# A change to a kernel

A Trainium2 kernel in raw Bass. Each change is traced through the code before it is run; then its result is given, and at the end why.

## The inputs

From the reference program:

~~~python
kernel_name = 'mk_vit_tower_cls_d1_tok_img512_r4_f48026'
~~~

The reference program's inputs, by name, type and shape:

~~~text
x: float32 [8, 512, 64, 2]
cls_tok: float32 [1, 1, 128]
L0_tok_w1: float32 [64, 8]
L0_tok_w2: float32 [64, 8]
L0_tok_w3: float32 [64, 64]
L0_tok_w4: float32 [64, 8]
L0_tok_w5: float32 [64, 8]
L0_tok_w6: float32 [64, 64]
L0_tok_w7: float32 [64, 8]
L0_tok_w8: float32 [64, 8]
L0_tok_w9: float32 [64, 64]
L0_tok_w10: float32 [64, 8]
L0_tok_w11: float32 [64, 8]
L0_tok_w12: float32 [64, 64]
L0_tok_alpha: float32 [1]
L0_tok_gamma: float32 [1]
L0_attn_Wq: float32 [128, 512]
L0_attn_Wk: float32 [128, 512]
L0_attn_rel_content_bias: float32 [1, 8, 1, 64]
L0_ffn_Wr: float32 [128, 8]
L0_ffn_br: float32 [8]
L0_ffn_W1: float32 [8, 128, 512]
L0_ffn_b1: float32 [8, 512]
L0_ffn_W2: float32 [8, 512, 128]
L0_ffn_b2: float32 [8, 128]
~~~

## The kernel

This version passes the check below. Parts that the changes do not touch are left out, as marked.

~~~python
from contextlib import ExitStack
import numpy as np
import concourse.bass as bass
from concourse import mybir
B, L, C = 8, 512, 64
D = 2 * C
DQ = C // 8
ATT = 4
H, DK = 8, 64
DV = D // H
EX, F = 8, 512
P = 128
LT = L // P
# ... lines 14 to 20 left out
AX_X = mybir.AxisListType.X
ROWS = 32
SHIFT = 3 * DQ
VW = C + 2
C_ID, C_SEL, C_HALF, C_IOTA = 0, P, 3 * P, 4 * P
C_MQ, C_MK, C_ONE, C_NHALF = C_IOTA + EX, C_IOTA + EX + 1, C_IOTA + EX + 2, C_IOTA + EX + 3
C_HOT = C_NHALF + 1
C_W = C_HOT + EX * B
# ... lines 29 to 46 left out
        c[e, C_HOT + e * B:C_HOT + (e + 1) * B] = 1.0
    return c
# ... lines 49 to 65 stand in the diff
        if s[0] in ELEMENT_KINDS:
            out.append(s)
            waiting.append(s)
            if len(waiting) > lag:
                out.append(("use", waiting.pop(0)))
            continue
        needs = {"norm": ("exp",), "mix": ("tanh",), "fin": ("relu",)}.get(s[0], ())
        while any(w[0] in needs for w in waiting):
# ... lines 74 to 90 stand in the diff
            return ctx.enter_context(nc.sbuf_tensor(name, shape, dt))
        def sem(name):
            return ctx.enter_context(nc.semaphore(name))
        con = sb("con", [P, C_W])
        wqk = sb("wqk", [P, 2 * P])
# ... lines 96 to 106 left out
        clsr = sb("clsr", [B, D])
        clsx = sb("clsx", [B, D])
# ... lines 109 to 114 left out
        cc = sb("cc", [P, 24])
        xin = sb("xin", [P, L])
        trnd = sb("trnd", [P, L], F32R)
        kz = sb("kz", [P, ATT, L], F32R)
        qs = sb("qs", [P, L], F32R)
        v1h, v1l = sb("v1h", [P, LT * ATT, VW], F32R), sb("v1l", [P, LT * ATT, VW], F32R)
        nm = sb("nm", [P, LT, P])
# ... lines 122 to 124 left out
        h1, h2 = sb("h1", [P, LT, D]), sb("h2", [P, LT, D])
        x = sb("x", [P, LT, D])
        xT = sb("xT", [P, L])
# ... lines 128 to 132 left out
        tk, tq = sb("tk", [P, L]), sb("tq", [P, L])
        sm = sb("sm", [P, 192])
        mx8 = sb("mx8", [P, LT, 8])
        ix8 = sb("ix8", [P, LT, 8], U32)
        rt = sb("rt", [P, 4, LT, EX])
        cwT = sb("cwT", [EX, L])
        mo = sb("mo", [P, 4, L])
# ... lines 140 to 145 left out
        W = ctx.enter_context(nc.psum_tensor("W", [P, 4, L], F32))
        AC = ctx.enter_context(nc.psum_tensor("AC", [P, 2, L], F32))
        M = ctx.enter_context(nc.psum_tensor("M", [P, L], F32))
        Y = ctx.enter_context(nc.psum_tensor("Y", [P, L], F32))
        ident = con[:, C_ID:C_ID + P]
# ... lines 151 to 153 left out
        hc = x[0:B, 2, :]
# ... lines 155 to 159 left out
        wts_in = [sem(f"wts_in{i}") for i in range(4)]
        wts_hi = sem("wts_hi")
        wts_lo = sem("wts_lo")
        pool_set = sem("pool_set")
        setup_pe, setup_dve, setup_act = sem("setup_pe"), sem("setup_dve"), sem("setup_act")
        xin_ready = sem("xin_ready")
        w_ready = sem("w_ready")
        w_read = [sem("w_read0"), sem("w_read1")]
        m_ready = sem("m_ready")
        m_read = sem("m_read")
# ... lines 170 to 175 stand in the diff
        var_ready = sem("var_ready")
        rstd_ready = sem("rstd_ready")
        x_ready = sem("x_ready")
# ... lines 179 to 183 left out
        logits_ready = sem("logits_ready")
        ex_ready = sem("ex_ready")
        cw_ready = sem("cw_ready")
# ... lines 187 to 195 left out
        tail_pe, tail_act, tail_pool, tail_done = sem("tail_pe"), sem("tail_act"), sem("tail_pool"), sem("tail_done")
        tail_dve, tail_z, tail_t, tail_x = sem("tail_dve"), sem("tail_z"), sem("tail_t"), sem("tail_x")
        tail_dve_l, tail_dve_w, tail_cols = sem("tail_dve_l"), sem("tail_dve_w"), sem("tail_cols")
        credit = [(prod_ready, 2), (acc_added, 2), (out_ready, 1), (fin_ready, 1), (out_done, 16)]
        def wait(eng, s, n, per, k):
            k += sum(c for t, c in credit if t is s)
            if isinstance(n, int):
                if n * per + k > 0:
# ... lines 204 to 212 stand in the diff
            at, k = {}, 0
            for s in steps:
                if takes.get(s[0], 0):
# ... lines 216 to 229 stand in the diff
                return self.e_at[step] % 2
            def wait_full(self, eng, step, j=0):
                wait(eng, w_ready, self.full, NW, self.w0 + self.w_at[step] + j + 1)
            def wait_read(self, eng, step, j=0, before=0):
                k = self.w0 + self.w_at[step] + j
# ... lines 235 to 249 stand in the diff
        nhalf = con[:, C_NHALF:C_NHALF + 1]
        m32 = e[:, 0, :].rearrange("p (h d) -> p h d", h=H)
# ... lines 252 to 254 left out
        def _(sp):
            sp.sem_inc(out_done, 16)
# ... lines 257 to 277 stand in the diff
                        wait(sp, cwd_done, m, 16, 16)
                        apart(sp)
                        wait(sp, prod_ready, m, EX, ex - 1)
                        sp.dma_start(cwb[:, ex % 2, :], cwd[ex:ex + 1, :].partition_broadcast(P)
                                     ).then_inc(cwb_ready[ex % 2], 16)
                    if s[0] == "fin":
                        wait(sp, out_ready, m, 1, 1)
                        if isinstance(m, int):
                            dst = A["out"][m, 1:L + 1, :].rearrange("(t p) d -> p t d", p=P)
# ... lines 287 to 293 stand in the diff
                                wait(sp, cwb_ready[k], m, 8 * EX, 8 * EX)
                        sp.dma_start(cwd, cwT[:]).then_inc(cwd_done, 16)
            rounds(sp, body)
            sp.wait_ge(tail_dve, 1)
            sp.dma_start(A["out"][:, 0, :], x[0:B, 3, :]).then_inc(tail_done, 16)
# ... lines 299 to 302 left out
        def _(pool):
# ... lines 304 to 313 left out
            def split_weights(c):
                pool.wait_ge(wts_hi, c + 1)
                hi, lo = (w1h, w1l) if c < EX else (w2h, w2l)
                g.tensor_tensor(lo[:, c % EX, :], mo[:, c % 4, :], hi[:, c % EX, :], ALU.subtract).then_inc(wts_lo, 1)
            def rstd(n, k):
                wait(pool, var_ready, n, 2, k + 1)
                g.tensor_tensor(sm[:, S_RS:S_RS + LT], sm[:, S_VE:S_VE + LT], nhalf.to_broadcast([P, LT]),
                                ALU.pow).then_inc(rstd_ready, 1)
            def values(n):
# ... lines 323 to 326 left out
                for lo in range(2):
                    for t in range(LT):
                        xv = x[:, t, :].rearrange("p (k q d) -> p k q d", k=2, q=4)
                        v = vz[:, t, :, :].rearrange("p (k q) c -> p k (q c)", k=2)
                        for q in range(4):
                            at = q * P + q * 2 * DV
# ... lines 333 to 338 left out
                        ins.then_inc(vz_ready, 1)
                    else:
# ... lines 341 to 353 stand in the diff
                    if s[0] == "use" and s[1][0] == "relu" and s[1][1] % 2 == 1:
                        ex = s[1][1] // 2
                        wait(pool, prod_ready, r.m, EX, ex + 1)
                        if ex == 0:
                            wait(pool, fin_ready, r.m, 1, 0)
                            apart(pool)
                            g.tensor_copy(acc[:], prod[:, 0, :]).then_inc(acc_added, 1)
                        else:
                            wait(pool, acc_added, r.m, EX, ex)
                            g.tensor_tensor(acc[:], acc[:], prod[:, ex % 2, :], ALU.add).then_inc(acc_added, 1)
# ... lines 364 to 367 left out
        def _(act):
# ... lines 369 to 371 left out
            def split_weights(c):
                act.wait_ge(wts_in[c % 4], 16 * (c // 4 + 1))
                a.copy((w1h if c < EX else w2h)[:, c % EX, :], mo[:, c % 4, :]).then_inc(wts_hi, 1)
            def elements(r, s):
# ... lines 376 to 388 left out
                else:
                    for k in range(2):
                        a.activation(dst[:, k, :], src[:, k, :], ACT.Relu, bias=b1T[:, 2 * i + k:2 * i + k + 1])
                    r.wait_e(act, parts_used, s, 2)
                    for k in range(2):
# ... lines 394 to 409 stand in the diff
                        r.wait_e(act, parts_used, s[1])
# ... lines 411 to 434 stand in the diff
                        h = s[1]
# ... lines 436 to 455 stand in the diff
            act.wait_ge(tail_dve_w, 1)
# ... lines 457 to 463 left out
        def _(dve):
# ... lines 465 to 467 left out
            links = [0]
            def link(ins, n=0, per=0):
# ... lines 470 to 477 stand in the diff
                apart(dve)
                for t in range(tiles):
                    ins = v.bn_aggr(mv[0:rows, 2 * t:2 * t + 2], bn[0:rows, 6 * t:6 * t + 6])
# ... lines 481 to 501 stand in the diff
                link(ins, n, per)
                apart(dve)
                for t in range(T):
# ... lines 505 to 520 stand in the diff
                                      float(DK) ** -0.5, None, ALU.mult)
            v.tensor_copy(u[:], Y[:, 0:H])
# ... lines 523 to 543 left out
            setup_links = links[0]
            def split(r, s):
# ... lines 546 to 548 left out
                if s[0] == "tanh":
                    v.tensor_copy(eh[:, es, :], e[:, es, :]).then_inc(hi_ready, 1)
# ... lines 551 to 561 stand in the diff
                        ex = s[1][1] // 2
# ... lines 563 to 565 left out
                        v.scalar_tensor_tensor(prod[:, ex % 2, :], Y[:], b2T[:, ex:ex + 1], cwb[:, ex % 2, :],
                                               ALU.add, ALU.mult).then_inc(prod_ready, 1)
                    elif s[0] == "fin":
                        wait(dve, fin_ready, m, 1, 1)
                        wait(dve, out_done, m, 16, 0)
                        v.tensor_tensor(outs[:].rearrange("p t d -> p (t d)"), Y[:],
# ... lines 572 to 589 stand in the diff
                        t, pair = divmod(s[1], 2)
# ... lines 591 to 595 left out
                    elif s[0] == "shift":
                        lastmax = ("max", N_MAX - 1)
# ... lines 598 to 606 stand in the diff
                        o = W[:, :, 0:ATT * (C + 1)].rearrange("p t (s k c) -> p t s k c", s=2, k=2)
                        den = sm[:, S_DEN:S_DEN + 16].rearrange("p (t s k) -> p t s k", s=2, k=2)
# ... lines 609 to 614 left out
                        ins = v.tensor_tensor(hv, o[:, :, :, 1, 0:C], den[:, :, :, 1:2].to_broadcast([P, LT, 2, C]),
                                              ALU.mult)
# ... lines 617 to 637 stand in the diff
                        links[0] += 1
                        wait(dve, chain, n, per, links[0])
                        dst = colc[:, n:n + 1] if isinstance(n, int) else colc[:, bass.ds(n, 1)]
                        v.tensor_scalar(dst, sm[:, S_ST:S_ST + 1], sm[:, S_SX:S_SX + 1], None, ALU.add)
                    elif s[0] == "g":
# ... lines 643 to 647 left out
                        v.tensor_tensor(gl[:, h % 2, :], gf[:], gh[:, h % 2, :], ALU.subtract).then_inc(g_ready, 1)
                    elif s[0] == "mix":
                        wait(dve, m_ready, n, NM, MU["mix"])
                        if m is not None:
                            wait(dve, out_ready, m, 1, 1)
# ... lines 653 to 691 stand in the diff
            link(v.tensor_copy(gf[:, 0:EX * FB * B], AC[:, 0, 0:EX * FB * B]))
            link(v.tensor_copy(gh[:, 0, 0:EX * FB * B], gf[:, 0:EX * FB * B]))
            v.tensor_tensor(gl[:, 0, 0:EX * FB * B], gf[:, 0:EX * FB * B], gh[:, 0, 0:EX * FB * B], ALU.subtract
                            ).then_inc(tail_x, 1)
# ... lines 696 to 698 left out
        def _(pe):
            mm, tr = nc.tensor.matmul, nc.tensor.transpose
# ... lines 701 to 728 left out
            def tile(t):
                return slice(t * P, (t + 1) * P)
            def use(r, s):
                kind, i = s
                es = r.eslot(s)
                r.wait_e(pe, parts_ready, s)
# ... lines 735 to 741 stand in the diff
                                    (eh[:, es, el_], el[:, es, el_]), half == 0 and k == 0, half == 1 and k == 1)
                elif kind == "tanh":
                    h, half = divmod(i, 2)
                    if h % 4 == 0 and half == 0:
                        wait(pe, ac_read[h // 4], r.n, 3, 2)
# ... lines 747 to 752 left out
                else:
# ... lines 754 to 757 left out
                    for k in range(2):
                        f, el_ = tile(2 * half + k), slice(k * L, (k + 1) * L)
                        ins = three(Y[:], (w2h[:, ex, f], w2l[:, ex, f]), (eh[:, es, el_], el[:, es, el_]),
# ... lines 761 to 767 stand in the diff
                        use(r, i)
                        continue
                    if kind in W_KINDS:
# ... lines 771 to 780 stand in the diff
                            ins = mm(W[:, 2 * r.slot(s, 1) + t // 2, c0:c0 + ATT * C], xin[:, tile(t)], wv[:],
                                     start=True, stop=True)
                        ins.then_inc(w_ready, 1)
                    elif kind == "max":
# ... lines 785 to 804 stand in the diff
                        ins.then_inc(w_ready, 1)
                    elif kind == "norm":
                        r.wait_read(pe, s, 1, before=1)
                        for k in range(2):
                            wait(pe, ac_read[k], n, 3, 2)
                        for t in range(LT):
                            for at in range(ATT):
                                ins = tr(W[:, t, at * (C + 1):(at + 1) * (C + 1)], ot[0:C + 1, at, tile(t)],
# ... lines 813 to 826 stand in the diff
                        if i == 0:
                            wait(pe, xp_ready, n, 1, 1)
                        wait(pe, m_read, n, NM, MU["g"] + i - 1)
                        three(M[:], (mh[:, i, :], ml[:, i, :]), (xh[:], xl[:]), True, True).then_inc(m_ready, 1)
# ... lines 831 to 838 left out
                    elif kind == "mix":
                        for k in range(2):
                            wait(pe, ac_read[k], n, 3, 3)
                        wait(pe, ck_ready, n, 1, 1)
                        wait(pe, m_read, n, NM, MU["mix"] - 1)
                        for t in range(LT):
                            mm(M[:, tile(t)], AT[:, 0, tile(t)], con[:, C_SEL:C_SEL + P], start=True, stop=False)
# ... lines 846 to 860 stand in the diff
                        ins.then_inc(m_ready, 1)
# ... lines 862 to 884 left out
            tr(M[0:B, 0:P], colc[:], ident).then_inc(tail_pe, 1)
            pe.wait_ge(tail_x, 1)
            tr(M[:, 0:B], clsx[:], ident[0:B, 0:B]).then_inc(tail_pe, 1)
            pe.wait_ge(tail_x, 2)
# ... lines 889 to 896 stand in the diff
                three(W[0:B, ex % 4, :], (xch, xcl), (w1h[:, ex, :], w1l[:, ex, :]), False, True).then_inc(tail_z, 1)
                if ex == 0:
                    pe.wait_ge(tail_dve_w, 1)
                    tr(M[0:EX, 0:B], rt[0:B, 0, 0, :], ident[0:B, 0:B]).then_inc(tail_pe, 1)
# ... lines 901 to 919 left out
    wqk, wv = np.zeros((D, 2 * P), f4), np.zeros((D, ATT * C), f4)
# ... lines 921 to 926 left out
    xT = i["x"].transpose(0, 3, 2, 1).reshape(B, D, L)
    Wq, Wk = i["L0_attn_Wq"], i["L0_attn_Wk"]
    W1, W2, b1, b2 = i["L0_ffn_W1"], i["L0_ffn_W2"], i["L0_ffn_b1"], i["L0_ffn_b2"]
# ... lines 930 to 951 left out
    A = {k: nc.dram_tensor(f"in_{k}", a.shape, F32, kind="ExternalInput").ap() for k, a in arrays.items()}
# ... lines 953 to 956 left out
~~~

## The check

Each version is built for the chip and then run in the instruction-level simulator with its race detector on. The run must end, and the outputs must be finite and agree with the reference within bounds. A version can fail by a data race, a semaphore race, a deadlock, NaN or inf, wrong values, a read of memory that it has not written, or a refusal by the build. The simulator fills memory that was never written with NaN and refuses most reads of bytes that still belong to an earlier tile.

## Change 1, to the kernel above

~~~diff
--- before.py
+++ after.py
@@ -49,17 +49,33 @@
 N_MAX, N_EXP, N_TANH, N_RELU = 2 * LT, 2 * ATT, 2 * H, 2 * EX
 ELEMENT_KINDS = ("exp", "tanh", "relu")
 LAG = 2
-ATTN_LINKS = 27
-def attention_steps():
-    s = [("proj", 0)] + [("max", i) for i in range(N_MAX)] + [("shift", 0)]
-    s += [("exp", i) for i in range(N_EXP)] + [("norm", 0), ("ln1", 0), ("gates", 0)]
-    s += [("g", 0)]
-    for h in range(H):
-        s += [("g", h + 1)] * (h + 1 < H) + [("tanh", 2 * h), ("tanh", 2 * h + 1)]
-    s += [("mix", 0), ("route", 0)]
-    return s
-def expert_steps():
-    return [("relu", i) for i in range(N_RELU)] + [("fin", 0)]
+CHAIN = 26
+def one(*kinds):
+    return [(k, 0) for k in kinds]
+def some(kind, a, b):
+    return [(kind, i) for i in range(a, b)]
+FIRST_HALF = one("proj") + some("max", 0, N_MAX) + one("shift") + some("exp", 0, N_EXP)
+ORDER = (
+    some("relu", 0, 2) + one("norm") + some("relu", 2, 3) + one("ln1") + some("relu", 3, 4) + one("xT")
+    + some("relu", 4, 5) + one("xp", "tk") + some("relu", 5, 6) + one("tq", "g")
+)
+for h_ in range(H):
+    ORDER += [("g", h_ + 1)] * (h_ + 1 < H) + some("tanh", 2 * h_, 2 * h_ + 1)
+    ORDER += some("relu", 6 + 2 * h_, 7 + 2 * h_) if h_ < 5 else []
+    ORDER += one("proj") if h_ == 5 else some("max", h_ - 6, h_ - 5) if h_ > 5 else []
+    ORDER += some("tanh", 2 * h_ + 1, 2 * h_ + 2)
+    ORDER += some("relu", 7 + 2 * h_, 8 + 2 * h_) if h_ < 5 else []
+    ORDER += one("fin") if h_ == 6 else []
+ORDER += (
+    some("max", 2, 3) + one("mix") + some("max", 3, 5) + one("ln2") + some("max", 5, 6) + one("yT")
+    + some("max", 6, 7) + one("yp") + some("max", 7, 8) + one("logits") + one("shift") + one("top2")
+    + some("exp", 0, 3) + one("cwT") + some("exp", 3, N_EXP)
+)
+FIRST_KINDS, EXPERT_KINDS = ("proj", "max", "shift", "exp"), ("relu", "fin")
+NO_EXPERTS = [s for s in ORDER if s[0] not in EXPERT_KINDS]
+NO_FIRST = [s for s in ORDER if s[0] not in FIRST_KINDS]
+EXPERTS = [s for s in ORDER if s[0] in EXPERT_KINDS]
+assert sorted(FIRST_HALF) == sorted(s for s in ORDER if s[0] in FIRST_KINDS) and len(EXPERTS) == N_RELU + 1
 def with_uses(steps, lag):
     out, waiting = [], []
     for s in steps:
@@ -74,17 +90,6 @@
             out.append(("use", waiting.pop(0)))
         out.append(s)
     return out + [("use", w) for w in waiting]
-def merge(a, e):
-    out, k = [], 0
-    for s in a:
-        if s[0] == "mix":
-            out += e[k:]
-            k = len(e)
-        out.append(s)
-        if s[0] in ("max", "tanh", "exp") and s[1] % 2 == 1 and k < len(e):
-            out += e[k:k + 1]
-            k += 1
-    return out
 def build(nc, A):
     with ExitStack() as ctx:
         def sb(name, shape, dt=F32):
@@ -170,6 +175,9 @@
         ac_read = [sem("ac_read0"), sem("ac_read1")]
         hi_ready = sem("hi_ready")
         parts_ready = sem("parts_ready")
+        q_made = sem("q_made")
+        q_ready = sem("q_ready")
+        v1_hi = sem("v1_hi")
         parts_used = sem("parts_used")
         rounded = sem("rounded")
         shift_ready = sem("shift_ready")
@@ -204,9 +212,6 @@
                     eng.wait_ge(s, n * per + k)
             else:
                 eng.wait_ge(s, n * per + k)
-        first = with_uses(attention_steps(), LAG)
-        both = with_uses(merge(attention_steps(), expert_steps()), LAG)
-        last = with_uses(expert_steps(), LAG)
         W_KINDS = {"proj": 2, "max": 1, "norm": 2, "exp": 1, "tanh": 1, "relu": 1}
         E_KINDS = {k: 1 for k in ELEMENT_KINDS}
         def positions(steps, takes):
@@ -216,14 +221,13 @@
                     at[s] = k
                     k += takes[s[0]]
             return at, k
-        (W1, NW1), (E1, NE1) = positions(first, W_KINDS), positions(first, E_KINDS)
-        (W2, NW), (E2, NE) = positions(both, W_KINDS), positions(both, E_KINDS)
-        (W3, _), (E3, _) = positions(last, W_KINDS), positions(last, E_KINDS)
-        assert NW1 % 2 == NW % 2 == NE1 % 2 == NE % 2 == 0
+        (_, NW), (_, NE) = positions(ORDER, W_KINDS), positions(ORDER, E_KINDS)
         class Round:
-            def __init__(self, steps, n, m, w_at, e_at, full, w0, e0):
-                self.steps, self.n, self.m = steps, n, m
-                self.w_at, self.e_at, self.full, self.w0, self.e0 = w_at, e_at, full, w0, e0
+            def __init__(self, steps, n, n1, m, full, w0, e0):
+                self.steps, self.n, self.n1, self.m = with_uses(steps, LAG), n, n1, m
+                (self.w_at, self.w_all), (self.e_at, self.e_all) = positions(steps, W_KINDS), positions(steps, E_KINDS)
+                self.full, self.w0, self.e0 = full, w0, e0
+                assert w0 % 2 == e0 % 2 == NW % 2 == NE % 2 == 0
             def slot(self, step, j=0):
                 return (self.w_at[step] + j) % 2
             def eslot(self, step):
@@ -235,15 +239,23 @@
                 wait(eng, w_read[k % 2], self.full, NW // 2, k // 2 + 1 - before)
             def wait_e(self, eng, s, step, before=0):
                 wait(eng, s, self.full, NE, self.e0 + self.e_at[step] + 1 - before)
+        r0 = Round(FIRST_HALF, None, 0, None, 0, 0, 0)
+        r1 = Round(NO_EXPERTS, 0, 1, None, 0, r0.w_all, r0.e_all)
+        W1, E1 = r0.w_all + r1.w_all, r0.e_all + r1.e_all
+        LOOP = B - 2
+        r8 = Round(NO_FIRST, B - 1, None, B - 2, LOOP, W1, E1)
+        r9 = Round(EXPERTS, None, None, B - 1, LOOP, W1 + r8.w_all, E1 + r8.e_all)
         def rounds(eng, body):
-            body(Round(first, 0, None, W1, E1, 0, 0, 0))
-            with eng.Fori(1, B) as b:
-                body(Round(both, b, b - 1, W2, E2, b - 1, NW1, NE1))
-            body(Round(last, None, B - 1, W3, E3, B - 1, NW1, NE1))
+            body(r0)
+            body(r1)
+            with eng.Fori(1, B - 1) as b:
+                body(Round(ORDER, b, b + 1, b - 1, b - 1, W1, E1))
+            body(r8)
+            body(r9)
         def apart(eng):
             eng.sem_inc(carried, 1)
-        MU = {"q": 1, "qs": 2, "xT": 3, "tk": 4, "tq": 5, "g": 6, "mix": 14, "yT": 15, "logits": 16, "cwT": 17}
-        NM = 17
+        MU = {"xT": 1, "tk": 2, "tq": 3, "g": 4, "mix": 12, "yT": 13, "logits": 14, "cwT": 15}
+        NM = 15
         XC, BK, TCC, CCX, T1, LOGIT = 0, 1, 2, 3, 4, 5
         VAR, RSTD, MV, BN = 8, 9, 10, 12
         S_BN, S_MV, S_VE, S_RS, S_DEN, S_MX, S_SX, S_ST, S_SB, S_R = 0, 24, 32, 36, 48, 64, 80, 81, 82, 96
@@ -257,21 +269,25 @@
             for dst, src in SMALL:
                 sp.dma_start(dst[:], A[src]).then_inc(consts_in, 16)
             sp.dma_start(xin[:], A["xT"][0]).then_inc(xin_ready, 16)
-            for c in range(2 * EX):
+            def load_weights(c):
                 if c >= 4:
                     sp.wait_ge(wts_lo, c - 3)
-                src = A["w1"][:, c, :] if c < EX else A["w2"][:, c - EX, :]
-                sp.dma_start(mo[:, c % 4, :], src).then_inc(wts_in[c % 4], 16)
-            sp.wait_ge(wts_lo, 2 * EX)
+                if c < 2 * EX:
+                    src = A["w1"][:, c, :] if c < EX else A["w2"][:, c - EX, :]
+                    sp.dma_start(mo[:, c % 4, :], src).then_inc(wts_in[c % 4], 16)
+            for c in range(4):
+                load_weights(c)
             def body(r):
-                n, m = r.n, r.m
+                n, n1, m = r.n, r.n1, r.m
                 for s in r.steps:
-                    if s[0] == "proj" and s[1] == 0 and n is not None:
+                    if r is r1 and s[0] == "tanh":
+                        load_weights(s[1] + 4)
+                    if s[0] == "proj":
                         r.wait_full(sp, s, 1)
-                        if isinstance(n, int):
-                            sp.dma_start(xin[:], A["xT"][n + 1]).then_inc(xin_ready, 16)
+                        if isinstance(n1, int):
+                            sp.dma_start(xin[:], A["xT"][n1 + 1]).then_inc(xin_ready, 16)
                         else:
-                            sp.dma_start(xin[:], A["xT"][bass.ds(n + 1, 1)].rearrange("a p n -> p (a n)")
+                            sp.dma_start(xin[:], A["xT"][bass.ds(n1 + 1, 1)].rearrange("a p n -> p (a n)")
                                          ).then_inc(xin_ready, 16)
                     if s[0] == "relu" and s[1] % 2 == 0:
                         ex = s[1] // 2
@@ -287,7 +303,7 @@
                         else:
                             dst = A["out"][bass.ds(m, 1), 1:L + 1, :].rearrange("a (t p) d -> p (a t) d", p=P)
                         sp.dma_start(dst, outs[:]).then_inc(out_done, 16)
-                    if s[0] == "route":
+                    if s[0] == "cwT":
                         wait(sp, m_read, n, NM, MU["cwT"])
                         if m is not None:
                             for k in range(2):
@@ -341,13 +357,12 @@
                         ins.then_inc(vz_hi, 1)
                         wait(pool, vz_hi, n, 1, 1)
             def body(r):
-                wsplit = 0
                 for s in r.steps:
-                    if r.m is None and s[0] in ("max", "tanh") and wsplit < 2 * EX:
-                        split_weights(wsplit)
-                        wsplit += 1
+                    if r is r1 and s[0] == "tanh":
+                        split_weights(s[1])
+                    if s[0] == "norm":
+                        rstd(r.n, 1)
                     if s[0] == "ln1":
-                        rstd(r.n, 1)
                         values(r.n)
                     if s[0] == "mix":
                         rstd(r.n, 2)
@@ -394,16 +409,17 @@
                         ins = a.activation(dh[:, k, :], src[:, k, :], ACT.Relu, bias=b1T[:, 2 * i + k:2 * i + k + 1])
                     ins.then_inc(w_read[slot], 1)
             def body(r):
-                n = r.n
-                wsplit = 0
+                n, n1 = r.n, r.n1
                 for s in r.steps:
+                    if r is r1 and s[0] == "tanh":
+                        split_weights(s[1])
                     if s[0] in ELEMENT_KINDS:
                         elements(r, s)
                     elif s[0] == "use" and s[1][0] == "exp" and s[1][1] % 2 == 1:
                         at = s[1][1] // 2
                         r.wait_e(act, parts_used, s[1])
-                        if at == 0 and not isinstance(n, int):
-                            wait(act, m_ready, n, NM, MU["mix"] - NM)
+                        if at == 0 and n is not None:
+                            wait(act, m_ready, n, NM, MU["mix"])
                         a.copy(ot[0:C + 1, at, :], AC[0:C + 1, at % 2, :]).then_inc(ac_read[at % 2], 1)
                     elif s[0] == "use" and s[1][0] == "tanh" and s[1][1] in (H - 1, 2 * H - 1):
                         k = s[1][1] // H
@@ -411,24 +427,22 @@
                         a.copy(AT[:, k, :], AC[:, k, :]).then_inc(ac_read[k], 1)
                     elif s[0] == "proj":
                         r.wait_full(act, s)
-                        if not isinstance(n, int):
-                            wait(act, m_read, n, NM, MU["qs"] - NM)
+                        wait(act, q_ready, n1, 2, 0)
                         a.activation(trnd[:], W[:, 2 * r.slot(s), :], ACT.Identity,
                                      bias=con[:, C_ONE:C_ONE + 1]).then_inc(rounded, 1)
-                        wait(act, m_ready, n, NM, MU["q"])
+                        wait(act, q_made, n1, 2, 1)
                         r.wait_read(act, s)
-                        a.copy(trnd[:], M[:]).then_inc(rounded, 1)
+                        a.copy(trnd[:], AC[:, 0, :]).then_inc(rounded, 1)
                     elif s[0] == "shift":
-                        wait(act, m_ready, n, NM, MU["qs"])
-                        a.copy(trnd[:], M[:]).then_inc(rounded, 1)
-                    elif s[0] == "ln1":
+                        wait(act, q_made, n1, 2, 2)
+                        a.copy(trnd[:], AC[:, 0, :]).then_inc(rounded, 1)
+                    elif s[0] == "xT":
                         wait(act, m_ready, n, NM, MU["xT"])
                         a.activation(xT[:], M[:], ACT.Identity, accum_out=sm[:, S_SX:S_SX + 1]).then_inc(m_read, 1)
-                    elif s[0] == "gates":
+                    elif s[0] == "tk":
                         wait(act, m_ready, n, NM, MU["tk"])
-                        if not isinstance(n, int):
-                            pass
                         a.activation(tk[:], M[:], ACT.Tanh, scale=0.5, bias=cc[:, BK:BK + 1]).then_inc(m_read, 1)
+                    elif s[0] == "tq":
                         wait(act, m_ready, n, NM, MU["tq"])
                         a.activation(tq[:], M[:], ACT.Tanh, scale=0.5).then_inc(m_read, 1)
                     elif s[0] == "g":
@@ -436,20 +450,16 @@
                         wait(act, m_ready, n, NM, MU["g"] + h)
                         wait(act, g_ready, n, H, h)
                         a.activation(gf[:], M[:], ACT.Identity, bias=u[:, h:h + 1]).then_inc(m_read, 1)
-                    elif s[0] == "mix":
+                    elif s[0] == "yT":
                         wait(act, m_ready, n, NM, MU["yT"])
                         a.copy(xT[:], M[:]).then_inc(m_read, 1)
-                    elif s[0] == "route":
+                    elif s[0] == "logits":
                         wait(act, logits_ready, n, 1, 1)
                         a.activation(rt[:, 1, :, :], rt[:, 0, :, :], ACT.Exp).then_inc(ex_ready, 1)
+                    elif s[0] == "cwT":
                         wait(act, m_ready, n, NM, MU["cwT"])
                         wait(act, cwd_done, n, 16, 0)
                         a.copy(cwT[:], M[0:EX, :]).then_inc(m_read, 1)
-                    if r.m is None and s[0] in ("max", "tanh") and wsplit < 2 * EX:
-                        split_weights(wsplit)
-                        wsplit += 1
-                if r.m is None:
-                    assert wsplit == 2 * EX
             rounds(act, body)
             act.wait_ge(tail_dve_l, 1)
             a.activation(rt[0:B, 1, 0, :], rt[0:B, 0, 0, :], ACT.Exp).then_inc(tail_act, 1)
@@ -470,8 +480,7 @@
                 links[0] += 1
                 ins.then_inc(chain, 1)
                 wait(dve, chain, n, per, links[0])
-            def layer_norm(src, dst, tiles, n, per, k_rstd, rows=P, bn=None, mv=None, ve=None, rs=None,
-                           rstd=rstd_ready, n_rstd=None, per_rstd=0):
+            def moments(src, tiles, rows, bn, mv, ve, n, per):
                 for t in range(tiles):
                     ins = v.bn_stats(bn[0:rows, 6 * t:6 * t + 6], src(t))
                 link(ins, n, per)
@@ -481,21 +490,22 @@
                 link(ins, n, per)
                 v.tensor_scalar(ve[0:rows, 0:tiles], mv[0:rows, 1:2 * tiles:2], LN_EPS, None, ALU.add
                                 ).then_inc(var_ready, 1)
-                wait(dve, rstd, n_rstd, per_rstd, k_rstd)
+            def normalise(src, dst, tiles, rows, mv, rs):
                 for t in range(tiles):
                     ins = v.tensor_scalar(dst(t), src(t), mv[0:rows, 2 * t:2 * t + 1], rs[0:rows, t:t + 1],
                                           ALU.subtract, ALU.mult)
                 return ins
-            def top2(rows, T, n, per, exp_sem, n_e, per_e, k_e, lg_sem):
-                r0, r1, r2, r3 = (rt[0:rows, i, 0:T, :] for i in range(4))
-                mxs, den = sm[0:rows, S_MX:S_MX + T], sm[0:rows, S_R:S_R + T]
-                link(v.tensor_reduce(mxs, r0, AX_X, ALU.max), n, per)
-                v.tensor_tensor(r0, r0, mxs.unsqueeze(2).to_broadcast([rows, T, EX]), ALU.subtract
-                                ).then_inc(lg_sem, 1)
-                wait(dve, exp_sem, n_e, per_e, k_e)
-                link(v.tensor_reduce(den, r1, AX_X, ALU.add), n, per)
+            def less_maximum(rows, T, n, per, signal):
+                r0_, mxs = rt[0:rows, 0, 0:T, :], sm[0:rows, S_MX:S_MX + T]
+                link(v.tensor_reduce(mxs, r0_, AX_X, ALU.max), n, per)
+                v.tensor_tensor(r0_, r0_, mxs.unsqueeze(2).to_broadcast([rows, T, EX]), ALU.subtract
+                                ).then_inc(signal, 1)
+            def top2(rows, T, n, per):
+                r0_, r1_, r2_, r3_ = (rt[0:rows, i, 0:T, :] for i in range(4))
+                den = sm[0:rows, S_R:S_R + T]
+                link(v.tensor_reduce(den, r1_, AX_X, ALU.add), n, per)
                 link(v.reciprocal(den, den), n, per)
-                link(v.tensor_tensor(r1, r1, den.unsqueeze(2).to_broadcast([rows, T, EX]), ALU.mult), n, per)
+                link(v.tensor_tensor(r1_, r1_, den.unsqueeze(2).to_broadcast([rows, T, EX]), ALU.mult), n, per)
                 apart(dve)
                 for t in range(T):
                     ins = v.max(mx8[0:rows, t, :], rt[0:rows, 1, t, :])
@@ -505,16 +515,16 @@
                     ins = v.max_index(ix8[0:rows, t, :], mx8[0:rows, t, :], rt[0:rows, 1, t, :])
                 link(ins, n, per)
                 iota = con[0:rows, C_IOTA:C_IOTA + EX].unsqueeze(1).to_broadcast([rows, T, EX])
-                v.tensor_tensor(r2, iota, ix8[0:rows, 0:T, 0:1].to_broadcast([rows, T, EX]), ALU.is_equal)
-                link(v.tensor_tensor(r3, iota, ix8[0:rows, 0:T, 1:2].to_broadcast([rows, T, EX]), ALU.is_equal),
+                v.tensor_tensor(r2_, iota, ix8[0:rows, 0:T, 0:1].to_broadcast([rows, T, EX]), ALU.is_equal)
+                link(v.tensor_tensor(r3_, iota, ix8[0:rows, 0:T, 1:2].to_broadcast([rows, T, EX]), ALU.is_equal),
                      n, per)
-                link(v.tensor_tensor(r2, r2, r3, ALU.add), n, per)
-                return v.tensor_tensor(r0, r2, r1, ALU.mult)
+                link(v.tensor_tensor(r2_, r2_, r3_, ALU.add), n, per)
+                return v.tensor_tensor(r0_, r2_, r1_, ALU.mult)
             dve.wait_ge(consts_in, 16 * len(SMALL))
-            ins = layer_norm(lambda t: clsr[:], lambda t: clsx[:], 1, 0, 0, 1, rows=B, bn=cc[:, BN:BN + 6],
-                             mv=cc[:, MV:MV + 2], ve=cc[:, VAR:VAR + 1], rs=cc[:, RSTD:RSTD + 1],
-                             n_rstd=0, per_rstd=0)
-            ins.then_inc(setup_dve, 1)
+            moments(lambda t: clsr[:], 1, B, cc[:, BN:BN + 6], cc[:, MV:MV + 2], cc[:, VAR:VAR + 1], 0, 0)
+            dve.wait_ge(rstd_ready, 1)
+            normalise(lambda t: clsr[:], lambda t: clsx[:], 1, B, cc[:, MV:MV + 2], cc[:, RSTD:RSTD + 1]
+                      ).then_inc(setup_dve, 1)
             dve.wait_ge(setup_pe, 2)
             for k in range(2):
                 ins = v.tensor_scalar(m32[:, 4 * k:4 * k + 4, :], AC[:, k, :].rearrange("p (h d) -> p h d", h=4),
@@ -551,11 +561,10 @@
                     wait(dve, hi_ready, r.n, N_TANH, s[1] + 1)
                 v.tensor_tensor(el[:, es, :], e[:, es, :], eh[:, es, :], ALU.subtract).then_inc(parts_ready, 1)
             def body(r):
-                n, m = r.n, r.m
-                if n is not None:
-                    links[0] = setup_links
+                n, n1, m = r.n, r.n1, r.m
+                links[0] = setup_links
                 for s in r.steps:
-                    per = ATTN_LINKS
+                    per = CHAIN
                     if s[0] in ELEMENT_KINDS:
                         split(r, s)
                     elif s[0] == "use" and s[1][0] == "relu" and s[1][1] % 2 == 1:
@@ -572,18 +581,19 @@
                                         h2[:].rearrange("p t d -> p (t d)"), ALU.add).then_inc(out_ready, 1)
                     elif s[0] == "proj":
                         b0, b1 = 2 * r.slot(s), 2 * r.slot(s, 1)
-                        wait(dve, rounded, n, 3, 1)
+                        wait(dve, rounded, n1, 3, 1)
                         for a in range(ATT):
                             q = slice(a * ROWS, (a + 1) * ROWS)
                             ins = v.scalar_tensor_tensor(kz[q, a, :], trnd[q, :], con[q, C_MK:C_MK + 1], W[q, b0, :],
                                                          ALU.mult, ALU.add)
                         ins.then_inc(w_read[r.slot(s)], 1)
-                        wait(dve, rounded, n, 3, 2)
-                        v.scalar_tensor_tensor(qs[:], trnd[:], con[:, C_MQ:C_MQ + 1], M[:], ALU.mult, ALU.add
-                                               ).then_inc(m_read, 1)
+                        wait(dve, rounded, n1, 3, 2)
+                        v.scalar_tensor_tensor(qs[:], trnd[:], con[:, C_MQ:C_MQ + 1], AC[:, 0, :], ALU.mult, ALU.add
+                                               ).then_inc(q_ready, 1)
                         r.wait_full(dve, s, 1)
                         vv = W[:, b1:b1 + 2, :].rearrange("p k (g c) -> p (k g) c", c=C)
-                        link(v.tensor_copy(v1h[:, :, 0:C], vv), n, per)
+                        v.tensor_copy(v1h[:, :, 0:C], vv).then_inc(v1_hi, 1)
+                        wait(dve, v1_hi, n1, 1, 1)
                         v.tensor_tensor(v1l[:, :, 0:C], vv, v1h[:, :, 0:C], ALU.subtract
                                         ).then_inc(w_read[r.slot(s, 1)], 1)
                     elif s[0] == "max":
@@ -598,9 +608,9 @@
                         r.wait_read(dve, lastmax)
                         r.wait_read(dve, ("max", N_MAX - 2))
                         v.tensor_copy(nm[:, :, SHIFT + 1::ROWS], nm[:, :, SHIFT::ROWS]).then_inc(shift_ready, 1)
-                        wait(dve, rounded, n, 3, 3)
-                        v.scalar_tensor_tensor(qs[:], trnd[:], con[:, C_MQ:C_MQ + 1], M[:], ALU.mult, ALU.add
-                                               ).then_inc(m_read, 1)
+                        wait(dve, rounded, n1, 3, 3)
+                        v.scalar_tensor_tensor(qs[:], trnd[:], con[:, C_MQ:C_MQ + 1], AC[:, 0, :], ALU.mult, ALU.add
+                                               ).then_inc(q_ready, 1)
                     elif s[0] == "norm":
                         assert r.slot(s) == 0
                         r.wait_full(dve, s, 1)
@@ -617,21 +627,23 @@
                         ins.then_inc(w_read[0], 1)
                         r.wait_read(dve, s)
                         v.tensor_tensor(h1[:], h1[:], x[:], ALU.add).then_inc(w_read[1], 1)
+                        r.wait_read(dve, s, 1)
+                        moments(lambda t: h1[:, t, :], LT, P, sm[:, S_BN:], sm[:, S_MV:], sm[:, S_VE:], n, per)
                     elif s[0] == "ln1":
-                        r.wait_read(dve, ("norm", 0), 1)
-                        ins = layer_norm(lambda t: h1[:, t, :], lambda t: x[:, t, :], LT, n, per, 2,
-                                         bn=sm[:, S_BN:], mv=sm[:, S_MV:], ve=sm[:, S_VE:], rs=sm[:, S_RS:],
-                                         n_rstd=n, per_rstd=2)
-                        ins.then_inc(x_ready, 1)
+                        wait(dve, rstd_ready, n, 2, 2)
+                        normalise(lambda t: h1[:, t, :], lambda t: x[:, t, :], LT, P, sm[:, S_MV:], sm[:, S_RS:]
+                                  ).then_inc(x_ready, 1)
+                    elif s[0] == "xp":
                         wait(dve, m_read, n, NM, MU["xT"])
                         link(v.tensor_copy(xh[:], xT[:]), n, per)
                         v.tensor_tensor(xl[:], xT[:], xh[:], ALU.subtract).then_inc(xp_ready, 1)
                         link(v.tensor_tensor(sm[:, S_SB:S_SB + 1], sm[:, S_SX:S_SX + 1], cc[:, XC:XC + 1], ALU.add),
                              n, per)
-                    elif s[0] == "gates":
+                    elif s[0] == "tk":
                         wait(dve, m_read, n, NM, MU["tk"])
                         v.tensor_scalar(tk[:], tk[:], cc[:, XC:XC + 1], sm[:, S_SB:S_SB + 1], ALU.mult, ALU.add
                                         ).then_inc(ck_ready, 1)
+                    elif s[0] == "tq":
                         wait(dve, m_read, n, NM, MU["tq"])
                         v.tensor_tensor_reduce(out=tq[:], in0=tq[:], in1=xT[:], scale=1.0, scalar=0.0, op0=ALU.mult,
                                                op1=ALU.add, accum_out=sm[:, S_ST:S_ST + 1]).then_inc(chain, 1)
@@ -653,39 +665,46 @@
                         v.tensor_tensor(h2[:].rearrange("p t d -> p (t d)"), M[:],
                                         h1[:].rearrange("p t d -> p (t d)"), ALU.add).then_inc(m_read, 1)
                         wait(dve, m_read, n, NM, MU["mix"])
+                        moments(lambda t: h2[:, t, :], LT, P, sm[:, S_BN:], sm[:, S_MV:], sm[:, S_VE:], n, per)
+                    elif s[0] == "ln2":
+                        wait(dve, rstd_ready, n, 2, 3)
                         wait(dve, vz_ready, n, 1, 1)
-                        ins = layer_norm(lambda t: h2[:, t, :], lambda t: x[:, t, :], LT, n, per, 3,
-                                         bn=sm[:, S_BN:], mv=sm[:, S_MV:], ve=sm[:, S_VE:], rs=sm[:, S_RS:],
-                                         n_rstd=n, per_rstd=2)
-                        ins.then_inc(x_ready, 1)
+                        normalise(lambda t: h2[:, t, :], lambda t: x[:, t, :], LT, P, sm[:, S_MV:], sm[:, S_RS:]
+                                  ).then_inc(x_ready, 1)
+                    elif s[0] == "yp":
                         wait(dve, m_read, n, NM, MU["yT"])
                         link(v.tensor_copy(yh[:], xT[:]), n, per)
                         v.tensor_tensor(yl[:], xT[:], yh[:], ALU.subtract).then_inc(yp_ready, 1)
-                    elif s[0] == "route":
+                    elif s[0] == "logits":
                         wait(dve, m_ready, n, NM, MU["logits"])
                         v.tensor_tensor(rt[:, 0, :, :], M[:, 0:LT * EX].rearrange("p (t e) -> p t e", e=EX),
                                         brb[:].unsqueeze(1).to_broadcast([P, LT, EX]), ALU.add).then_inc(m_read, 1)
                         wait(dve, m_read, n, NM, MU["logits"])
-                        top2(P, LT, n, per, ex_ready, n, 1, 1, logits_ready).then_inc(cw_ready, 1)
+                        less_maximum(P, LT, n, per, logits_ready)
+                    elif s[0] == "top2":
+                        wait(dve, ex_ready, n, 1, 1)
+                        top2(P, LT, n, per).then_inc(cw_ready, 1)
                 if n is not None:
-                    assert links[0] - setup_links == ATTN_LINKS, links[0] - setup_links
+                    assert links[0] - setup_links == CHAIN, links[0] - setup_links
             rounds(dve, body)
-            links[0] = setup_links + B * ATTN_LINKS
+            links[0] = setup_links + B * CHAIN
             link(v.tensor_scalar(colc[:], colc[:], cc[:, CCX:CCX + 1], 0.5, ALU.add, ALU.mult))
             v.tensor_copy(sm[:, 0:1], con[:, 0:1]).then_inc(tail_cols, 1)
             dve.wait_ge(tail_pe, 1)
             link(v.tensor_tensor(hc, clsr[:], M[0:B, 0:P], ALU.add))
-            ins = layer_norm(lambda t: hc, lambda t: clsx[:], 1, 0, 0, 1, rows=B, bn=cc[:, BN:BN + 6],
-                             mv=cc[:, MV:MV + 2], ve=cc[:, VAR:VAR + 1], rs=cc[:, RSTD:RSTD + 1],
-                             rstd=tail_pool, n_rstd=0)
-            ins.then_inc(tail_x, 1)
+            moments(lambda t: hc, 1, B, cc[:, BN:BN + 6], cc[:, MV:MV + 2], cc[:, VAR:VAR + 1], 0, 0)
+            dve.wait_ge(tail_pool, 1)
+            normalise(lambda t: hc, lambda t: clsx[:], 1, B, cc[:, MV:MV + 2], cc[:, RSTD:RSTD + 1]
+                      ).then_inc(tail_x, 1)
             dve.wait_ge(tail_pe, 2)
             link(v.tensor_copy(xcT, M[:, 0:B]))
             link(v.tensor_copy(xch, xcT))
             v.tensor_tensor(xcl, xcT, xch, ALU.subtract).then_inc(tail_x, 1)
             dve.wait_ge(tail_pe, 3)
             link(v.tensor_tensor(rt[0:B, 0, 0, :], M[0:B, 0:EX], brb[0:B, :], ALU.add))
-            top2(B, 1, 0, 0, tail_act, 0, 0, 1, tail_dve_l).then_inc(tail_dve_w, 1)
+            less_maximum(B, 1, 0, 0, tail_dve_l)
+            dve.wait_ge(tail_act, 1)
+            top2(B, 1, 0, 0).then_inc(tail_dve_w, 1)
             dve.wait_ge(tail_pe, 4)
             v.tensor_copy(cwT[:, 0:B], M[0:EX, 0:B]).then_inc(tail_x, 1)
             dve.wait_ge(tail_pe, 5)
@@ -735,7 +754,7 @@
                 if kind == "exp":
                     at, half = divmod(i, 2)
                     if half == 0:
-                        wait(pe, ac_read[at % 2], r.n, 3, at // 2)
+                        wait(pe, ac_read[at % 2], r.n1, 3, at // 2)
                     for k in range(2):
                         g, el_ = (2 * half + k) * ATT + at, slice(k * L, (k + 1) * L)
                         ins = three(AC[0:C + 1, at % 2, :], (v1h[:, g, 0:C + 1], v1l[:, g, 0:C + 1]),
@@ -761,7 +780,7 @@
                                     half == 0 and k == 0, half == 1 and k == 1)
                 ins.then_inc(parts_used, 1)
             def body(r):
-                n, m = r.n, r.m
+                n, n1, m = r.n, r.n1, r.m
                 for s in r.steps:
                     kind, i = s
                     if kind == "use":
@@ -771,10 +790,10 @@
                         r.wait_read(pe, s, before=1)
                         slot = r.slot(s)
                     if kind == "proj":
-                        wait(pe, xin_ready, n, 16, 16)
+                        wait(pe, xin_ready, n1, 16, 16)
                         mm(W[:, 2 * slot, :], wqk[:, P:2 * P], xin[:], start=True, stop=True).then_inc(w_ready, 1)
-                        wait(pe, m_read, n, NM, 0)
-                        mm(M[:], wqk[:, 0:P], xin[:], start=True, stop=True).then_inc(m_ready, 1)
+                        wait(pe, ac_read[0], n1, 3, 0)
+                        mm(AC[:, 0, :], wqk[:, 0:P], xin[:], start=True, stop=True).then_inc(q_made, 1)
                         r.wait_read(pe, s, 1, before=1)
                         for t in range(LT):
                             c0 = (t % 2) * ATT * C
@@ -785,20 +804,20 @@
                         t, pair = divmod(i, 2)
                         if i == 0:
                             r.wait_read(pe, ("proj", 0))
-                            wait(pe, m_read, n, NM, MU["q"])
+                            wait(pe, q_ready, n1, 2, 1)
                         for k in range(2):
                             ins = mm(W[:, 2 * slot + k, :], qs[:, tile(t)], kz[:, 2 * pair + k, :], start=True, stop=True)
                         ins.then_inc(w_ready, 1)
                     elif kind == "shift":
-                        wait(pe, shift_ready, n, 1, 1)
+                        wait(pe, shift_ready, n1, 1, 1)
                         for t in range(LT):
-                            ins = mm(M[:, tile(t)], nm[:, t, :], ident, start=False, stop=t == LT - 1,
+                            ins = mm(AC[:, 0, tile(t)], nm[:, t, :], ident, start=False, stop=t == LT - 1,
                                      skip_group_check=True)
-                        ins.then_inc(m_ready, 1)
+                        ins.then_inc(q_made, 1)
                     elif kind == "exp":
                         at, half = divmod(i, 2)
                         if i == 0:
-                            wait(pe, m_read, n, NM, MU["qs"])
+                            wait(pe, q_ready, n1, 2, 2)
                             r.wait_read(pe, ("proj", 0), 1)
                         for k in range(2):
                             ins = mm(W[:, 2 * slot + k, :], kz[:, at, tile(2 * half + k)], qs[:], start=True, stop=True)
@@ -813,14 +832,16 @@
                                          ident[0:C + 1, 0:C + 1])
                             if t % 2:
                                 ins.then_inc(w_ready, 1)
-                    elif kind == "ln1":
+                    elif kind == "xT":
+                        wait(pe, m_read, n, NM, 0)
                         wait(pe, x_ready, n, 2, 1)
                         for t in range(LT):
                             ins = tr(M[:, tile(t)], x[:, t, :], ident)
                         ins.then_inc(m_ready, 1)
-                    elif kind == "gates":
+                    elif kind == "tk":
                         wait(pe, m_read, n, NM, MU["xT"])
                         mm(M[:], rrep[:], xT[:], start=True, stop=True).then_inc(m_ready, 1)
+                    elif kind == "tq":
                         wait(pe, m_read, n, NM, MU["tk"])
                         mm(M[:], grep[:], xT[:], start=True, stop=True).then_inc(m_ready, 1)
                     elif kind == "g":
@@ -846,15 +867,17 @@
                             mm(M[:, tile(t)], AT[:, 1, tile(t)], con[:, C_SEL + P:C_SEL + 2 * P], start=False, stop=False)
                             ins = mm(M[:, tile(t)], tk[:, tile(t)], con[:, C_HALF:C_HALF + P], start=False, stop=True)
                         ins.then_inc(m_ready, 1)
+                    elif kind == "yT":
                         wait(pe, x_ready, n, 2, 2)
                         for t in range(LT):
                             ins = tr(M[:, tile(t)], x[:, t, :], ident)
                         ins.then_inc(m_ready, 1)
-                    elif kind == "route":
+                    elif kind == "logits":
                         wait(pe, m_read, n, NM, MU["yT"])
                         for t in range(LT):
                             ins = mm(M[:, t * EX:(t + 1) * EX], xT[:, tile(t)], wr[:], start=True, stop=True)
                         ins.then_inc(m_ready, 1)
+                    elif kind == "cwT":
                         wait(pe, cw_ready, n, 1, 1)
                         for t in range(LT):
                             ins = tr(M[0:EX, tile(t)], rt[:, 0, t, :], ident)
@@ -889,8 +912,8 @@
             mm(M[0:B, 0:EX], xcT, wr[:], start=True, stop=True).then_inc(tail_pe, 1)
             for ex in range(EX):
                 if ex == 0:
-                    Round(last, None, B - 1, W3, E3, B - 1, NW1, NE1).wait_read(pe, ("relu", N_RELU - 1))
-                    Round(last, None, B - 1, W3, E3, B - 1, NW1, NE1).wait_read(pe, ("relu", N_RELU - 2))
+                    r9.wait_read(pe, ("relu", N_RELU - 1))
+                    r9.wait_read(pe, ("relu", N_RELU - 2))
                 if ex >= 4:
                     pe.wait_ge(tail_act, ex - 2)
                 mm(W[0:B, ex % 4, :], con[0:EX, C_HOT + ex * B:C_HOT + (ex + 1) * B], b1e[:], start=True, stop=False)
~~~

### Trace

1. The hunks, in order.
   - Step lists become `FIRST_HALF` and `ORDER`; `CHAIN = 26` replaces 27; `merge` is removed.
   - Semaphores `q_made`, `q_ready`, `v1_hi` are added.
   - `Round` gains `n1`; rounds are r0, r1, trips 1..6, r8, r9; `NM` falls from 17 to 15.
   - SP spreads the weight loads into r1's tanh steps; xin is keyed on `n1`; "route" becomes "cwT".
   - Pool: splits at r1's tanh; `rstd(n,1)` moves to "norm".
   - ACT: q is read from `AC[:, 0, :]`; gates, mix and route are cut into smaller steps.
   - DVE: `layer_norm` becomes `moments` plus `normalise`; `top2` loses its first half to `less_maximum`; v1h is ordered by `v1_hi`.
   - PE: q and its shift go to AC bank 0; M steps are split; the tail uses r9.

2. Coverage. `FIRST_HALF` holds proj, max 0..7, shift, exp 0..7. `ORDER` places proj at h_=5, max 0 and 1 at h_=6 and 7, then 2, 3-4, 5, 6, 7, and exp 0..2 and 3..7. relu is 0..5 followed by 6..15 over h_=0..4, with fin at h_=6. The assert holds.

3. W and E counting. NW = 2+8+2+8+16+16 = 52, NE = 40. r0 takes W 18 and E 8. r1 takes W 36 and E 24, so W1 = 54 and E1 = 32. Six trips run (b = 1..6), `full` = b-1 = 0..5, and LOOP = 6 for r8. r8 takes W 34 and E 32, so r9 starts at W1+34 and E1+32. All are even. norm sits at position 2 in `ORDER` and `NO_FIRST`, and 0 in `NO_EXPERTS`: slot 0 each time, as asserted.

4. Inputs. The first load gives `xin_ready` 16. r0 (n1=0) loads row 1, r1 loads row 2, trip b loads row b+2, the last being 8. The old code also reached row n+1 = 8. proj waits 16*n1+16, and the reload waits for the V matmuls, which follow both other reads of xin. This closes.

5. Can q overwrite a live AC bank 0? r1 and each loop trip have three `ac_read[0]` increments: exp at=0, at=2, and the first half of tanh. proj waits `ac_read[0], n1, 3, 0`: 0 in r0; 3 in r1, after two from r0 and one from tanh 7; 6 on trip 1. proj stands after tanh 10, and lag 2 has already issued `use` of tanh 7. Heads 4..7 write bank 1. The bank is free then.

6. Does q survive until the shift matmul? Between proj and shift, bank 0 gets no other matmul: remaining tanh uses go to bank 1, while mix, yT and logits go to M. The proj matmul has `start=True`, so its bits remain set and `start=False` adds; the Trainium skill (PSUM) says a matmul without `first_mm` accumulates where the bit is set. max 0 waits `q_ready` 2*n1+1, so the first DVE read precedes the shift. exp 0 waits 2*n1+2 before bank 0 is reused by exp uses. ACT and DVE reads of the bank are separated by `rounded`. Closed, including bank conflicts.

7. trnd has three writers per round. The first waits `q_ready` 2*n1, after the preceding shift's DVE read. The second waits proj's `w_read`, after kz. The third waits `q_made` 2*n1+2, which follows PE's wait for `q_ready` 2*n1+1. Each DVE read waits `rounded` 3*n1+1, +2, +3. qs is rewritten at shift only after both last max reads, whose W results come after the max matmuls. The next proj's qs write follows `q_made`, behind the older exp matmuls, and the PSUM page says matmuls complete in order.

8. v1h: DVE increments `v1_hi` and waits n1+1 before reading it back. That removes one chain link. The printed links are moments 2+2, xp 2, tq 1, yp 1, less_maximum 1 and top2 7, sixteen in all. The unprinted norm and g lines are unchanged, so 27-1 = 26 follows. r0 and r9 have n None; nothing printed in their steps links.

9. M order: xT 1, tk 2, tq 3, g 4..11, mix 12, yT 13, logits 14, cwT 15. ACT supplies xT, tk, tq, g, yT, cwT reads; DVE supplies mix and logits. PE's waits match: g i waits 3+i, mix waits 11, logits 13; cwT waits `cw_ready`, after the logits read. The next xT waits 15*n. No two M steps cross, because q has left that bank.

10. Is there a cycle at logits/shift/top2? DVE does logits, raises `logits_ready`, does shift, then waits `ex_ready`. ACT does logits' Exp before its shift. PE does logits, then waits `shift_ready`, which DVE raises before waiting for `rounded`. At proj between tanh 10 and 11, PE, ACT and DVE hold the same order. Pool runs `rstd(n,1)` at norm, after DVE's norm moments and before DVE's ln1 wait. No cycle remains.

11. Weights. Is the removed `sp.wait_ge(wts_lo, 2 * EX)` needed by PE? In r1, SP at tanh i waits `wts_lo` i+1 and loads c=i+4; c=16..19 only wait, ending at 16. r1's xin load for row 2 is now issued before tanh 11, so xin no longer proves all splits complete. However Pool issues all sixteen splits before mix's `rstd(0,2)`; that feeds DVE's ln2, `x_ready`, and PE's yT. Each split waited on ACT's `wts_hi`. The GPSIMD page lets each core start the next instruction after its own share, so completion of rstd on all cores covers earlier shares. The first relu is in trip 1, after yT. The ordering closes by this longer path.

12. Other carried buffers. ot is rewritten at use exp 1 after `m_ready` for mix, beyond norm's transposes. h2 is read by fin before mix, which waits `out_ready`. yh/yl are rewritten after PE's yT, behind every relu matmul. cwT's SP store waits for all `cwb_ready` loads of m. x at ln2 waits `vz_ready`; at the next norm, yT's reads were already waited for through `m_read`. `S_MX` is used by logits between max 7 and shift, but shift reads nm; max's lines are left out.

13. Setup on AC: DVE reads AC into m32, and r0's proj now writes bank 0 without an older `ac_read`. The intervening PE waits are left out; no printed line shows a later AC reader unguarded. r8 has no proj, so `n1=None` is never used; r9 has only relu and fin. `tail_act` and `tail_pool` waits are kept beside their new calls.

14. Weighing: the riskiest new access is q in AC bank 0, closed by `wait(pe, ac_read[0], n1, 3, 0)` before it and `wait(pe, q_ready, n1, 2, 2)` after it. The weaker points are the weight ordering through rstd and the unseen setup lines. No fault followed from the printed code, so the forecast is that it passes.

Verdict before the run: it passes the check (chance of passing: 75 in 100).

### Result

The version passed the check.

## Why change 1 passed

A near version deadlocked:

~~~text
DeadlockException: Deadlock detected!
simulate(): machine quiescent with 42 timeline(s) still parked — deadlock:
  core 0 I-1836: parked on SemWait { wait: SyncWait { sync_type: semaphore, id: 125, ant_name: Some("rounded"), wait_mode: sem_ge_imm, wait_value: Some(4), wait_reg: None }, receive_overhead_ns: 7 }
  core 0 I-3483: parked on SemWait { wait: SyncWait { sync_type: semaphore, id: 111, ant_name: Some("xin_ready"), wait_mode: sem_ge_imm, wait_value: Some(32), wait_reg: None }, receive_overhead_ns: 29 }
[cut]
~~~

From that version to this one:

~~~diff
--- before.py
+++ after.py
@@ -270,13 +270,17 @@
                 sp.dma_start(dst[:], A[src]).then_inc(consts_in, 16)
             sp.dma_start(xin[:], A["xT"][0]).then_inc(xin_ready, 16)
-            for c in range(2 * EX):
+            def load_weights(c):
                 if c >= 4:
                     sp.wait_ge(wts_lo, c - 3)
-                src = A["w1"][:, c, :] if c < EX else A["w2"][:, c - EX, :]
-                sp.dma_start(mo[:, c % 4, :], src).then_inc(wts_in[c % 4], 16)
-            sp.wait_ge(wts_lo, 2 * EX)
+                if c < 2 * EX:
+                    src = A["w1"][:, c, :] if c < EX else A["w2"][:, c - EX, :]
+                    sp.dma_start(mo[:, c % 4, :], src).then_inc(wts_in[c % 4], 16)
+            for c in range(4):
+                load_weights(c)
             def body(r):
                 n, n1, m = r.n, r.n1, r.m
                 for s in r.steps:
+                    if r is r1 and s[0] == "tanh":
+                        load_weights(s[1] + 4)
                     if s[0] == "proj":
                         r.wait_full(sp, s, 1)
~~~

The place where this could most easily break is SP's order: the weight loads against the reload of `xin` for row 1. Pool and ACT now split weight c only at tanh c of r1. r1's `proj` stands between tanh 10 and tanh 11, and PE waits there for `xin_ready` 16*1+16 = 32.

In the near version SP's queue put all sixteen loads before any round. Splits 0 to 10 lift `wts_lo` to 11, so SP gets through c = 14 and stops at c = 15 on `sp.wait_ge(wts_lo, c - 3)`, which asks for 12. Split 11 is behind `proj` on ACT, which waits for PE's first W result, and PE waits for the row that SP has not yet loaded. The message fits: `xin_ready` parked at 32 (likely PE) and `rounded` at 4 = 3*1+1 (likely DVE in r1's `proj`).

Here `for c in range(4): load_weights(c)` waits for nothing, so r0's `proj` issues row 1. Later, `load_weights(s[1] + 4)` at tanh i waits for i+1 splits. Before r1's `proj` that asks for 11, which tanh 10 supplies. The rule, from the code: a queue must not wait for work that depends on a load it issues later.

On a chip. No chip run of this version is shown, and a pass in the simulator leaves that open.

The trace in hindsight. The forecast was right. 

Steps 4 and 11 hold the two halves of the decisive fact: r0 loads row 1, and SP at tanh i waits `wts_lo` i+1. Neither is joined to the SP cycle: step 11 asks only whether the splits precede PE's use, and step 10 tests "PE, ACT and DVE", without SP, before "No cycle remains". So the risk that the near version met was not closed expressly.

Step 6 rested partly on left-out tanh lines for the bank, step 8 on unprinted norm and g links, step 12 on max's lines, step 13 on setup lines. The pass settles these doubts, and the order of the weights, for the simulator on this run only.

To carry over. When work is moved to a later step of several queues, recheck every wait on its semaphore in the queue that issues loads: count which increments come before the first consumer of a load queued behind that wait.
